# Four layers of normalised spectral mixing with softmax-weighted complex masks

A Trainium2 kernel in raw Bass, and a series of changes to it. Each change is traced through the code, then its result is given.

For each of 4 layers and 11 channels the kernel walks 8 complex mask tiles, numbered t from 0 to 351, and every engine runs its own software pipeline over them. The sync queue loads masks into an eight-slot ring `raw`; the scalar engine squares them and computes inverse magnitudes and exponentials; Pool sums squares, forms `wT` and accumulates over j; the tensor engine transposes and multiplies through the PSUM tensors `QT`, `PA`, `PB` and `X`; Vector applies the masks. A prologue starts the pipeline, and `step` on each engine then works several tiles ahead of t for the early stages. Counting semaphores order the engines; those in `from_one` start at 1, so `past(n)` asks for n finished increments. At each layer start the group statistics and the Gaussian mixing factors are computed, and each channel ends with an inverse transform added to `xall`.

## The inputs

The reference program's inputs, by name, type and shape:

~~~text
x: float32 [8, 8, 11, 384]
L0_conv_knowledge_mask: complex64 [8, 11, 384, 384]
L0_conv_polarization: float32 [8]
L0_conv_gauss_mean: float32 [8]
L0_conv_gauss_std: float32 [8]
L1_conv_knowledge_mask: complex64 [8, 11, 384, 384]
L1_conv_polarization: float32 [8]
L1_conv_gauss_mean: float32 [8]
L1_conv_gauss_std: float32 [8]
L2_conv_knowledge_mask: complex64 [8, 11, 384, 384]
L2_conv_polarization: float32 [8]
L2_conv_gauss_mean: float32 [8]
L2_conv_gauss_std: float32 [8]
L3_conv_knowledge_mask: complex64 [8, 11, 384, 384]
L3_conv_polarization: float32 [8]
L3_conv_gauss_mean: float32 [8]
L3_conv_gauss_std: float32 [8]
~~~

## The kernel

This version passes the check below.

~~~python
import numpy as np
import concourse.bass as bass
import concourse.mybir as mybir
from contextlib import ExitStack
F32 = mybir.dt.float32
ALU = mybir.AluOpType
ACT = mybir.ActivationFunctionType
AX = mybir.AxisListType
B, N, C, S = 8, 8, 11, 384
LAYERS = 4
P = 128
BI = B * N
HALF = S // 2 + 1
REST = HALF - P
SCH = S // P
G, GE = 32, S // 32
TILES = N * C * LAYERS
RAW = 8
PIECE = 2
PIECES = -(-C // PIECE)
AHEAD = 4
SLOT = 256
TINY = 1e-17
GN_EPS = 1e-5
TWO_PI_HI = 6.28125
TWO_PI_LO = 2 * np.pi - 6.28125
ROUND = 12582912.0
COLS = {}
_at = 0
for _name, _n in (("ident", P), ("fold", P), ("samebatch", P), ("rows2", P), ("groupmean", BI),
                  ("pick16", 2 * B), ("spread8", P), ("onehot", N), ("rb", 2 * B), ("ones16", 2 * B)):
    COLS[_name] = (_at, _n)
    _at += _n
NCONST = _at
def constants():
    t = np.zeros((P, NCONST), np.float32)
    def put(name, m):
        a = COLS[name][0]
        t[:m.shape[0], a:a + m.shape[1]] = m
    ri, b, i = np.meshgrid(np.arange(2), np.arange(B), np.arange(N), indexing="ij")
    ri, b, i = ri.ravel(), b.ravel(), i.ravel()
    rb = np.repeat(np.arange(2), B), np.tile(np.arange(B), 2)
    put("ident", np.eye(P))
    put("fold", np.block([[np.eye(BI), -np.eye(BI)], [-np.eye(BI), np.eye(BI)]]))
    put("samebatch", (b[:BI, None] == b[None, :]) * 1.0)
    put("rows2", np.tile(np.eye(BI), (1, 2)))
    put("groupmean", (b[:BI, None] == b[None, :BI]) / (N * C * GE))
    put("pick16", (b[:BI, None] == rb[1][None, :]) * 1.0)
    put("spread8", (np.arange(N)[:, None] == i[None, :]) * 1.0)
    put("onehot", (i[:BI, None] == np.arange(N)[None, :]) * 1.0)
    put("rb", np.eye(2 * B))
    put("ones16", np.ones((1, 2 * B)))
    s = np.arange(S)
    ang = 2 * np.pi * ((s[:, None] * s[None, :]) % S) / S
    dft = np.stack([np.cos(ang), -np.sin(ang)], 1).reshape(SCH, P, 2, S).transpose(1, 0, 2, 3)
    w = np.where((s == 0) | (s == S // 2), 1.0, 2.0)[:, None, None] / (S * N)
    inv = np.stack([np.cos(ang), -np.sin(ang)], 1) * w
    idft = np.zeros((P, 2, 2, S))
    idft[:, 0] = inv[:P]
    idft[P - REST:, 1] = inv[P:HALF]
    f = np.float32
    return (t.astype(f), np.ascontiguousarray(dft.reshape(P, -1)).astype(f),
            np.ascontiguousarray(idft.reshape(P, -1)).astype(f))
def smear_layers(nc, x, masks, pols, means, stds, const_d, dft_d, idft_d, out):
    ctx = ExitStack()
    with ctx:
        def sb(name, *shape):
            return ctx.enter_context(nc.sbuf_tensor(name, list(shape), F32))
        def ps(name, *shape):
            return ctx.enter_context(nc.psum_tensor(name, list(shape), F32))
        def sem(name):
            return ctx.enter_context(nc.semaphore(name))
        raw = sb("raw", P, RAW, SCH, 2 * S)
        squares = sb("squares", P, SCH, 2 * S)
        qsum = sb("qsum", P, SCH, S)
        wT = sb("wT", P, 4, SCH, S)
        expT = sb("expT", P, 2, SCH, S)
        kmax = sb("kmax", P, 4, SCH)
        negk = sb("negk", P, 4, SCH)
        zsum = sb("zsum", P, 4, SCH)
        zinv = sb("zinv", P, SCH)
        En = sb("En", P, 2, 2, SCH, HALF)
        Et = sb("Et", P, 2, 2, SCH, HALF)
        szT = sb("szT", P, 2, SCH, 3 * B)
        szx = sb("szx", P, 2, 3 * BI)
        szrow = sb("szrow", P, 2, HALF)
        prod = sb("prod", P, 2, HALF)
        acc = sb("acc", P, 2, HALF)
        tmrow = sb("tmrow", 2 * B, N, HALF)
        mixB = sb("mixB", 2 * B, N, P)
        mixrow = sb("mixrow", 2 * B, C, N, N)
        sig = sb("sig", P, SCH + 1, 3 * BI)
        sigY = sb("sigY", P, 2, 3 * BI)
        signext = sb("signext", P, SCH + 1, 3 * BI)
        xT = sb("xT", P, SCH, BI)
        xall = sb("xall", BI, C + 2, S)
        xn = sb("xn", P, S)
        scr = sb("scr", P, PIECE, S)
        gsum = sb("gsum", BI, C, G)
        gtmp = scr[0:BI, 0, 0:C * G].rearrange("p (c g) -> p c g", g=G)
        gtot = sb("gtot", P, G)
        vpart = sb("vpart", BI, PIECES, G)
        mean = sb("mean", BI, G)
        rstd = sb("rstd", BI, G)
        dc = sb("dc", BI, C)
        dchot = sb("dchot", BI, C, N)
        nb = scr[:, 1, 0:C * N].rearrange("p (c n) -> p c n", n=N)
        xi = sb("xi", P, C)
        nb16 = sb("nb16", 2 * B, C, N)
        mixcol = sb("mixcol", P, C, N)
        keep = sb("keep", BI, C + 1)
        Yt = sb("Yt", P, 2, P)
        Ytmp = scr[:, 0, 0:2 * P].rearrange("p (k q) -> p k q", k=2)
        cst = sb("cst", P, NCONST)
        dft = sb("dft", P, SCH, 2, S)
        idft = sb("idft", P, 2, 2, S)
        tiny2 = sb("tiny2", P, 1)
        gneps = sb("gneps", P, 1)
        pcol0 = sb("pcol0", N, 3, LAYERS)
        prow0 = sb("prow0", 1, 3, LAYERS, N)
        pcol = sb("pcol", P, 5, LAYERS)
        prow = sb("prow", 2 * B, 5, LAYERS, N)
        ptmp = sb("ptmp", P, 2, LAYERS * N)
        lcol = sb("lcol", P, 3)
        lrow = sb("lrow", 2 * B, 3, N)
        QT = ps("QT", P, SCH, 512)
        PA = ps("PA", P, 1024)
        PB = ps("PB", P, 1024)
        X = ps("X", P, 512)
        def con(name, rows):
            a, n = COLS[name]
            return cst[0:rows, a:a + n]
        ident = con("ident", P)
        SM = X[:, 0:HALF]
        TM = X[0:2 * B, SLOT:SLOT + HALF]
        raw_loaded = [sem(f"raw_loaded{k}") for k in range(RAW)]
        consts_loaded = sem("consts_loaded")
        memset_done = sem("memset_done")
        squares_ready = sem("squares_ready")
        qsum_ready = sem("qsum_ready")
        qT_ready = sem("qT_ready")
        ln_done = sem("ln_done")
        rinv_ready = sem("rinv_ready")
        kmax_done = sem("kmax_done")
        negk_ready = sem("negk_ready")
        exp_ready = sem("exp_ready")
        w_ready = sem("w_ready")
        szT_ready = sem("szT_ready")
        szb_ready = sem("szb_ready")
        szrow_ready = sem("szrow_ready")
        wN_ready = sem("wN_ready")
        rT_ready = sem("rT_ready")
        En_ready = sem("En_ready")
        Et_ready = sem("Et_ready")
        smtm_ready = sem("smtm_ready")
        prod_ready = sem("prod_ready")
        tmrow_ready = sem("tmrow_ready")
        acc_done = sem("acc_done")
        Et_re_ready = sem("Et_re_ready")
        params_read = sem("params_read")
        dve_done = sem("dve_done")
        act_done = sem("act_done")
        params_ready = sem("params_ready")
        trig_in = sem("trig_in")
        trig_out = sem("trig_out")
        gtot_ready = sem("gtot_ready")
        mean_psum = sem("mean_psum")
        mean_ready = sem("mean_ready")
        centred = sem("centred")
        centred_sq = sem("centred_sq")
        vtot_ready = sem("vtot_ready")
        var_psum = sem("var_psum")
        rstd_ready = sem("rstd_ready")
        dchot_ready = sem("dchot_ready")
        nb_psum = sem("nb_psum")
        corr_ready = sem("corr_ready")
        mix_exp = sem("mix_exp")
        mix_ready = sem("mix_ready")
        xn_ready = sem("xn_ready")
        xT_psum = sem("xT_psum")
        xT_ready = sem("xT_ready")
        sig_psum = sem("sig_psum")
        signext_ready = sem("signext_ready")
        sig_ready = sem("sig_ready")
        sigY_ready = sem("sigY_ready")
        y_steps = sem("y_steps")
        mixB_ready = sem("mixB_ready")
        t1_psum = sem("t1_psum")
        ya_psum = sem("ya_psum")
        Yt_ready = sem("Yt_ready")
        y_psum = sem("y_psum")
        x_kept = sem("x_kept")
        pool_gate = sem("pool_gate")
        dve_gate = sem("dve_gate")
        x_final = sem("x_final")
        stored = sem("stored")
        class Tally:
            def __init__(self, per_layer, per_c):
                self.per_layer, self.per_c, self.n, self.base = per_layer, per_c, 0, 0
            def layer(self, l):
                if isinstance(self.base, int):
                    self.start = self.base + self.n
                self.base, self.n = l * (self.per_layer + C * self.per_c) + self.start, 0
            def channel(self, c):
                assert self.n == self.per_layer, (self.n, self.per_layer)
                self.base, self.n = self.base + self.per_layer + c * self.per_c, 0
            def end(self):
                assert self.n == self.per_c, (self.n, self.per_c)
            def next(self):
                self.n += 1
                return self.base + (self.n - 1)
        from_one = (x_kept, szb_ready, y_psum, Et_ready, prod_ready, sig_psum, sig_ready, ya_psum, tmrow_ready,
                    smtm_ready, acc_done, xT_psum, mixB_ready, Yt_ready, t1_psum,
                    x_final)
        def past(n):
            return n + 1
        def wait(eng, s, value):
            if not isinstance(value, int) or value > 0:
                eng.wait_ge(s, value)
        def prologue(step):
            for g in range(-AHEAD, 0):
                step(0, g)
        block = ctx.enter_context(nc.Block())
        @block.sync
        def _(eng):
            def load(l, n, j, t):
                eng.dma_start(raw[:, j % RAW, :, :],
                              masks[l][j, n].rearrange("(m p) f -> p m f", p=P)).then_inc(raw_loaded[j % RAW], 16)
            for s in from_one:
                eng.sem_inc(s, 1)
            load(0, 0, 0, 0)
            eng.dma_start(cst[:, :], const_d).then_inc(consts_loaded, 16)
            eng.dma_start(xall[:, 1:C + 1, :], x.rearrange("b i c s -> (b i) c s")).then_inc(consts_loaded, 16)
            for j in range(1, 4):
                load(0, 0, j, j)
            for k, par in enumerate((pols, means, stds)):
                for l in range(LAYERS):
                    eng.dma_start(pcol0[:, k, l:l + 1], par[l].rearrange("(i o) -> i o", o=1)).then_inc(consts_loaded, 16)
                    eng.dma_start(prow0[:, k, l, :], par[l].rearrange("(o i) -> o i", o=1)).then_inc(consts_loaded, 16)
            eng.dma_start(dft[:, :, :, :].rearrange("p a b s -> p (a b s)"), dft_d).then_inc(consts_loaded, 16)
            eng.dma_start(idft[:, :, :, :].rearrange("p a b s -> p (a b s)"), idft_d).then_inc(consts_loaded, 16)
            for j in range(4, RAW):
                load(0, 0, j, j)
            for l in range(LAYERS):
                with eng.Fori(1 if l == 0 else 0, C) as n:
                    it = n + l * C
                    for j in range(N):
                        eng.wait_ge(Et_ready, past((it - 1) * N + j + 1))
                        load(l, n, j, 0)
            for j in range(AHEAD):
                eng.wait_ge(Et_ready, past(TILES - N + j + 1))
                load(0, 0, j, 0)
            eng.wait_ge(x_final, past((C + 1) * LAYERS))
            eng.dma_start(out.rearrange("b i c s -> (b i) c s"), xall[:, 1:C + 1, :]).then_inc(stored, 16)
            eng.wait_ge(stored, 16)
            for j in range(AHEAD):
                eng.wait_ge(raw_loaded[j], 16 * (TILES // RAW + 1))
        N_CONST_LOADS = 4 + 2 * 3 * LAYERS
        @block.scalar
        def _(eng):
            eng.preload_act_table_set("natural_log_exp_and_others")
            eng.wait_ge(consts_loaded, 16 * N_CONST_LOADS)
            eng.wait_ge(memset_done, 1)
            eng.wait_ge(trig_in, 1)
            eng.activation(pcol[:, 3:5, :], ptmp[:, 0:2, 0:LAYERS], ACT.Sin).then_inc(trig_out, 1)
            eng.wait_ge(trig_in, 2)
            eng.activation(prow[:, 3:5, :, :].rearrange("p a l i -> p a (l i)"), ptmp[0:2 * B, :, :],
                           ACT.Sin).then_inc(trig_out, 1)
            eng.preload_act_table_set("natural_log_exp_and_others")
            def take_squares(t, j):
                eng.wait_ge(raw_loaded[j % RAW], (t - (j % RAW)) * 2 + 16)
                wait(eng, qsum_ready, t)
                eng.activation(squares[:, :, :], raw[:, j % RAW, :, :], ACT.Square).then_inc(squares_ready, 1)
            def inverse_magnitude(t, j):
                eng.wait_ge(qT_ready, t + 1)
                wait(eng, Et_ready, past(t - 3))
                w = wT[:, j % 4, :, :]
                eng.activation(w, QT[:, :, 0:S], ACT.Ln, bias=tiny2[:, 0:1]).then_inc(ln_done, 1)
                eng.wait_ge(ln_done, t + 1)
                eng.activation(w, w, ACT.Exp, scale=-0.5).then_inc(rinv_ready, 1)
            def exponentials(t, j):
                eng.wait_ge(negk_ready, t + 1)
                for k in range(SCH):
                    a = expT[:, j % 2, k, :]
                    e = eng.activation(a, a, ACT.Exp, bias=negk[:, j % 4, k:k + 1], accum_out=zsum[:, j % 4, k:k + 1])
                e.then_inc(exp_ready, 1)
            def rows_of_sz(t, j, c):
                eng.wait_ge(szb_ready, past(t + 1))
                eng.wait_ge(prod_ready, past(t))
                eng.activation(szrow[:, :, :], PA[:, 0:2 * HALF], ACT.Copy,
                               scale=mixcol[:, c, j:j + 1]).then_inc(szrow_ready, 1)
            def step(base, j, c=None):
                t = base + j
                if j + 4 >= 0:
                    take_squares(t + 4, j + 4)
                if c is not None:
                    if j == 4:
                        fetch_x(c[1])
                    if j == 5:
                        fetch_sig(c[1], c[2])
                    rows_of_sz(t, j, c[0])
                if j + 3 >= 0:
                    inverse_magnitude(t + 3, j + 3)
                if j + 2 >= 0:
                    exponentials(t + 2, j + 2)
            def fetch_x(f):
                eng.wait_ge(xT_psum, past(f + 1))
                eng.wait_ge(sig_psum, past(f))
                eng.activation(xT[:, :, :], PA[:, 0:S].rearrange("p (k r) -> p k r", r=P)[:, :, 0:BI],
                               ACT.Copy).then_inc(xT_ready, 1)
            def fetch_sig(f, copies):
                eng.wait_ge(sig_psum, past(f + 1))
                eng.wait_ge(sig_ready, past(copies))
                view = PB[:, 0:(SCH + 1) * 2 * BI].rearrange("p (a b) -> p a b", a=SCH + 1)
                eng.activation(signext[:, :, BI:3 * BI], view, ACT.Copy)
                eng.activation(signext[:, :, 0:BI], view[:, :, BI:2 * BI], ACT.Copy, scale=-1.0).then_inc(signext_ready, 1)
            prologue(step)
            with eng.Fori(0, LAYERS) as l:
                eng.wait_ge(mean_psum, l + 1)
                eng.activation(mean[:, :], PA[0:BI, 0:G], ACT.Copy).then_inc(mean_ready, 1)
                for k in range(PIECES):
                    n = min(PIECE, C - PIECE * k)
                    eng.wait_ge(centred, PIECES * l + k + 1)
                    eng.activation(scr[0:BI, 0:n, :], scr[0:BI, 0:n, :], ACT.Square).then_inc(centred_sq, 1)
                eng.wait_ge(var_psum, l + 1)
                eng.activation(rstd[:, :], PB[0:BI, 0:G], ACT.Ln, bias=gneps[0:BI, 0:1]).then_inc(act_done, 1)
                eng.wait_ge(act_done, 4 * l + 1)
                eng.activation(rstd[:, :], rstd[:, :], ACT.Exp, scale=-0.5).then_inc(rstd_ready, 1)
                eng.wait_ge(corr_ready, l + 1)
                eng.activation(mixcol[:, :, :], mixcol[:, :, :], ACT.Square).then_inc(act_done, 1)
                eng.activation(mixrow[:, :, :, :], mixrow[:, :, :, :], ACT.Square).then_inc(act_done, 1)
                eng.wait_ge(act_done, 4 * l + 3)
                eng.activation(mixcol[:, :, :], mixcol[:, :, :], ACT.Exp, scale=-0.5).then_inc(act_done, 1)
                eng.activation(mixrow[:, :, :, :], mixrow[:, :, :, :], ACT.Exp, scale=-0.5).then_inc(mix_exp, 1)
                fetch_x(l * (C + 1))
                fetch_sig(l * (C + 1), l * C)
                with eng.Fori(0, C) as c:
                    it = l * C + c
                    for j in range(N):
                        if j == 0:
                            eng.wait_ge(mix_ready, l + 1)
                        step(it * N, j, (c, it + l + 1, it + 1))
        @block.gpsimd
        def _(eng):
            eng.wait_ge(consts_loaded, 16 * N_CONST_LOADS)
            def sum_squares(t):
                eng.wait_ge(squares_ready, t + 1)
                wait(eng, qT_ready, t)
                v = squares[:, :, :].rearrange("p m (t r) -> p m t r", r=2)
                eng.tensor_tensor(qsum[:, :, :], v[:, :, :, 0], v[:, :, :, 1], ALU.add).then_inc(qsum_ready, 1)
            def weights(t, j):
                eng.wait_ge(exp_ready, t + 1)
                w = wT[:, j % 4, :, :]
                eng.tensor_tensor(w, w, expT[:, j % 2, :, :], ALU.mult).then_inc(w_ready, 1)
            def sum_over_j(t, j, f):
                eng.wait_ge(prod_ready, past(t + 1))
                if j == 0:
                    eng.wait_ge(ya_psum, past(f + 1))
                    eng.sem_inc(pool_gate, 1)
                    eng.tensor_copy(acc[:, :, :], prod[:, :, :]).then_inc(acc_done, 1)
                else:
                    eng.wait_ge(acc_done, past(t))
                    eng.tensor_tensor(acc[:, :, :], acc[:, :, :], prod[:, :, :], ALU.add).then_inc(acc_done, 1)
            def step(base, j, f=None):
                t = base + j
                if j + 4 >= 0:
                    sum_squares(t + 4)
                if f is not None and j > 0:
                    sum_over_j(t - 1, j - 1, f)
                if j + 2 >= 0:
                    weights(t + 2, j + 2)
            prologue(step)
            with eng.Fori(0, LAYERS) as l:
                with eng.Fori(0, C) as c:
                    it = l * C + c
                    f = it + l
                    for j in range(N):
                        if j == 2:
                            eng.wait_ge(mix_ready, l + 1)
                            eng.wait_ge(t1_psum, past(f + 1))
                            eng.tensor_tensor(
                                mixB[:, :, :].rearrange("p j (r i) -> p j r i", i=N),
                                con("rb", 2 * B).unsqueeze(1).unsqueeze(3).to_broadcast([2 * B, N, 2 * B, N]),
                                mixrow[:, c, :, :].unsqueeze(2).to_broadcast([2 * B, N, 2 * B, N]),
                                ALU.mult).then_inc(mixB_ready, 1)
                        step(it * N, j, f)
                    sum_over_j(it * N + N - 1, N - 1, f)
        @block.tensor
        def _(eng):
            def turn(out, in_):
                k = in_.shape[0]
                return eng.transpose(out, in_, cst[0:k, 0:k])
            eng.wait_ge(consts_loaded, 16 * N_CONST_LOADS)
            eng.matmul(PA[:, 0:3 * LAYERS], con("spread8", N), pcol0[:, :, :], start=True, stop=True)
            eng.matmul(PA[0:2 * B, 64:64 + 3 * LAYERS * N], con("ones16", 1), prow0[:, :, :, :],
                       start=True, stop=True).then_inc(params_ready, 1)
            def rows_of_sz(t):
                eng.wait_ge(szT_ready, t + 1)
                eng.wait_ge(Et_re_ready, t + 1)
                for u in range(2):
                    for k, n in ((0, P), (1, REST)):
                        last = turn(PA[:, u * HALF + k * P:u * HALF + k * P + n], szx[0:n, k, (1 - u) * BI:(3 - u) * BI])
                last.then_inc(szb_ready, 1)
            def transpose_squares(t):
                eng.wait_ge(qsum_ready, t + 1)
                wait(eng, kmax_done, t)
                for k in range(SCH):
                    for m in range(SCH):
                        last = turn(QT[:, k, m * P:(m + 1) * P], qsum[:, m, k * P:(k + 1) * P])
                last.then_inc(qT_ready, 1)
            def transpose_weights(t, j):
                eng.wait_ge(w_ready, t + 1)
                wait(eng, Et_ready, past(t))
                for m in range(SCH):
                    for k, n in ((0, P), (1, REST)):
                        last = turn(PB[:, m * SLOT + k * P:m * SLOT + k * P + n], wT[0:n, j % 4, k, m * P:(m + 1) * P])
                last.then_inc(wN_ready, 1)
            def transpose_raw(t, j, ri):
                if ri == 0:
                    wait(eng, szrow_ready, t)
                else:
                    eng.wait_ge(En_ready, t + 1)
                bank = (PA, PB)[ri]
                v = raw[:, j % RAW, :, :].rearrange("p m (t r) -> p m t r", r=2)
                for k in range(SCH):
                    for m, n in ((0, P), (1, REST)):
                        last = turn(bank[:, k * SLOT + m * P:k * SLOT + m * P + n], v[0:n, m, k * P:(k + 1) * P, ri])
                last.then_inc(rT_ready, 1)
            def products_sm(t, j):
                eng.wait_ge(En_ready, t + 1)
                wait(eng, prod_ready, past(t))
                wait(eng, tmrow_ready, past(t))
                for m in range(SCH):
                    for ri in range(2):
                        eng.matmul(SM, sig[:, m, (1 - ri) * BI:(3 - ri) * BI], En[:, j % 2, ri, m, :],
                                   start=(m == 0 and ri == 0), stop=(m == SCH - 1 and ri == 1))
            def products_tm(t, j):
                eng.wait_ge(Et_ready, past(t + 1))
                for k in range(SCH):
                    for ri in range(2):
                        last = eng.matmul(TM, szT[:, j % 2, k, (1 - ri) * B:(3 - ri) * B], Et[:, j % 2, ri, k, :],
                                          start=(k == 0 and ri == 0), stop=(k == SCH - 1 and ri == 1))
                last.then_inc(smtm_ready, 1)
            def step(base, j, it=None, f=None):
                t = base + j
                if j + 3 >= 0:
                    transpose_squares(t + 3)
                if it is not None:
                    between(t, j, it, f)
                if j + 1 >= 0:
                    transpose_weights(t + 1, j + 1)
                if it is not None:
                    if j == 0:
                        eng.wait_ge(sig_ready, past(it + 1))
                    rows_of_sz(t)
                if j + 1 >= 0:
                    transpose_raw(t + 1, j + 1, 0)
                if it is not None:
                    products_sm(t, j)
                if j + 1 >= 0:
                    transpose_raw(t + 1, j + 1, 1)
                if it is not None:
                    products_tm(t, j)
            def fetch_x(f):
                eng.wait_ge(xn_ready, f + 1)
                for k in range(SCH):
                    last = turn(PA[:, k * P:(k + 1) * P], xn[:, k * P:(k + 1) * P])
                last.then_inc(xT_psum, 1)
            def fetch_sig(f):
                eng.wait_ge(xT_ready, f + 1)
                for m in range(SCH + 1):
                    s0 = m * P if m < SCH else REST
                    for ri in range(2):
                        for k in range(SCH):
                            last = eng.matmul(PB[:, (2 * m + ri) * BI:(2 * m + ri + 1) * BI], dft[:, k, ri, s0:s0 + P],
                                              xT[:, k, :], start=(k == 0), stop=(k == SCH - 1))
                last.then_inc(sig_psum, 1)
            def finish_smears(it):
                eng.wait_ge(Et_re_ready, it * N + 1)
                eng.wait_ge(mixB_ready, past(it))
                eng.wait_ge(tmrow_ready, past(it * N))
                for k, s0 in ((0, 0), (1, REST)):
                    for j in range(N):
                        last = eng.matmul(PA[:, k * P:(k + 1) * P], tmrow[:, j, s0:s0 + P], mixB[:, j, :],
                                          start=(j == 0), stop=(j == N - 1))
                last.then_inc(t1_psum, 1)
                eng.wait_ge(acc_done, past(it * N))
                eng.wait_ge(Et_ready, past(it * N + 1))
                for k, s0 in ((0, 0), (1, REST)):
                    for ri in range(2):
                        a = k * P + ri * BI
                        last = eng.matmul(PB[:, a:a + BI], acc[:, ri, s0:s0 + P], con("fold", P)[:, ri * BI:(ri + 1) * BI],
                                          start=True, stop=True)
                last.then_inc(ya_psum, 1)
            def finish_y(f):
                eng.wait_ge(Yt_ready, past(f + 1))
                for k in range(2):
                    for ri in range(2):
                        last = eng.matmul(PA[0:BI, 0:S], Yt[:, k, ri * BI:(ri + 1) * BI], idft[:, k, ri, :],
                                          start=(k == 0 and ri == 0), stop=(k == 1 and ri == 1))
                last.then_inc(y_psum, 1)
            def between(t, j, it, f):
                if j == 0:
                    eng.wait_ge(signext_ready, f + 1)
                    finish_smears(it)
                    eng.wait_ge(Yt_ready, past(f + 1))
                if j == 2:
                    eng.wait_ge(Et_re_ready, t + 1)
                    finish_y(f)
                    eng.wait_ge(x_final, past(f + 1))
                if j == 4:
                    eng.wait_ge(Et_re_ready, t + 1)
                    fetch_x(f + 1)
                    eng.wait_ge(xT_ready, f + 2)
                if j == 5:
                    eng.wait_ge(Et_ready, past(t + 1))
                    fetch_sig(f + 1)
                    eng.wait_ge(signext_ready, f + 2)
            eng.wait_ge(params_read, 1)
            prologue(step)
            with eng.Fori(0, LAYERS) as l:
                eng.wait_ge(gtot_ready, l + 1)
                eng.wait_ge(Et_re_ready, l * C * N + 1)
                eng.wait_ge(x_final, past(l * (C + 1)))
                eng.matmul(PA[0:BI, 0:G], con("groupmean", P), gtot[:, :], start=True, stop=True).then_inc(mean_psum, 1)
                eng.wait_ge(vtot_ready, l + 1)
                eng.wait_ge(Et_ready, past(l * C * N + 1))
                eng.matmul(PB[0:BI, 0:G], con("groupmean", P), gtot[:, :], start=True, stop=True).then_inc(var_psum, 1)
                eng.wait_ge(dchot_ready, l + 1)
                eng.matmul(PA[:, 0:C * N], con("samebatch", BI), dchot[:, :, :], start=True, stop=True)
                eng.matmul(PA[:, 96:96 + C], con("rows2", BI), dc[:, :], start=True, stop=True)
                eng.matmul(PA[0:2 * B, 128:128 + C * N], con("pick16", BI), dchot[:, :, :],
                           start=True, stop=True).then_inc(nb_psum, 1)
                fetch_x(l * (C + 1))
                fetch_sig(l * (C + 1))
                with eng.Fori(0, C) as c:
                    it = l * C + c
                    for j in range(N):
                        step(it * N, j, it, it + l)
                finish_smears(l * C + C)
                finish_y(l * (C + 1) + C)
        @block.vector
        def _(eng):
            chain = Tally(per_layer=18, per_c=2 * N + 1)
            def then(ins):
                n = chain.next()
                ins.then_inc(dve_done, 1)
                eng.wait_ge(dve_done, n + 1)
            eng.memset(tiny2[:, :], TINY * TINY)
            eng.memset(keep[:, :], 0.0)
            eng.memset(xn[:, :], 0.0)
            eng.memset(gtot[:, :], 0.0)
            eng.memset(xall[:, 0, :], 0.0)
            eng.memset(xall[:, C + 1, :], 0.0)
            for a in (acc, tmrow, mixB, sig):
                eng.memset(a[:, :, :], 0.0)
            eng.memset(gneps[:, :], GN_EPS).then_inc(memset_done, 1)
            eng.wait_ge(memset_done, 1)
            eng.wait_ge(params_ready, 1)
            for k, (src, dst, n, w) in enumerate(((PA[:, 0:3 * LAYERS], pcol[:, 0:3, :], P, LAYERS),
                                                  (PA[0:2 * B, 64:64 + 3 * LAYERS * N],
                                                   prow[:, 0:3, :, :], 2 * B, LAYERS * N))):
                v = dst.rearrange("p a l -> p (a l)") if k == 0 else dst.rearrange("p a l i -> p (a l i)")
                ins = eng.tensor_copy(v, src)
                then(ins)
                pol, std = v[:, 0:w], v[:, 2 * w:3 * w]
                r, turns = ptmp[0:n, 0, 0:w], ptmp[0:n, 1, 0:w]
                then(eng.reciprocal(std, std))
                then(eng.tensor_scalar(turns, pol, 1 / (2 * np.pi), ROUND, ALU.mult, ALU.add))
                then(eng.tensor_scalar(turns, turns, ROUND, None, ALU.subtract))
                then(eng.scalar_tensor_tensor(r, turns, -TWO_PI_HI, pol, ALU.mult, ALU.add))
                then(eng.scalar_tensor_tensor(r, turns, -TWO_PI_LO, r, ALU.mult, ALU.add))
                then(eng.tensor_scalar(r, r, 3.1415925, -3.1415925, ALU.min, ALU.max))
                then(eng.tensor_scalar(turns, r, -1.0, None, ALU.mult))
                then(eng.tensor_tensor(turns, turns, r, ALU.max))
                then(eng.tensor_scalar(turns, turns, -1.0, np.pi / 2, ALU.mult, ALU.add))
                eng.tensor_scalar(turns, turns, 1.0, None, ALU.mult).then_inc(trig_in, 1)
                eng.wait_ge(trig_out, k + 1)
            eng.tensor_copy(zinv[:, 0:1], tiny2[:, :]).then_inc(params_read, 1)
            def magnitudes(t, j):
                eng.wait_ge(rinv_ready, t + 1)
                wait(eng, w_ready, t - 1)
                eng.sem_inc(dve_gate, 1)
                for k in range(SCH):
                    last = eng.tensor_tensor_reduce(expT[:, j % 2, k, :], QT[:, k, 0:S], wT[:, j % 4, k, :], 1.0, 0.0,
                                                    ALU.mult, ALU.max, kmax[:, j % 4, k:k + 1])
                last.then_inc(kmax_done, 1)
                eng.wait_ge(kmax_done, t + 1)
                eng.tensor_scalar(negk[:, j % 4, :], kmax[:, j % 4, :], -1.0, None, ALU.mult).then_inc(negk_ready, 1)
            def scaled_signal(t, j):
                eng.wait_ge(exp_ready, t + 1)
                eng.wait_ge(szb_ready, past(t))
                then(eng.reciprocal(zinv[:, :], zsum[:, j % 4, :]))
                v = sig[:, 0:SCH, :].rearrange("p k (q i) -> p k q i", i=N)[:, :, :, j]
                then(eng.tensor_tensor(szT[:, j % 2, :, :], v, zinv[:, :].unsqueeze(2).to_broadcast([P, SCH, 3 * B]), ALU.mult))
                eng.tensor_copy(szx[:, :, :].rearrange("p k (q i) -> p k q i", i=N),
                                szT[:, j % 2, 0:2, :].unsqueeze(3).to_broadcast([P, 2, 3 * B, N])).then_inc(szT_ready, 1)
            def view(bank):
                return bank[:, 0:SCH * SLOT].rearrange("p (k s) -> p k s", s=SLOT)[:, :, 0:HALF]
            def mask_natural(t, j):
                eng.wait_ge(wN_ready, t + 1)
                wait(eng, smtm_ready, past(t - 1))
                v = raw[:, j % RAW, :, :].rearrange("p m (t r) -> p m t r", r=2)
                eng.scalar_tensor_tensor(En[:, j % 2, 0, :, :], v[:, :, 0:HALF, 0], TINY, view(PB), ALU.add, ALU.mult)
                eng.tensor_tensor(En[:, j % 2, 1, :, :], v[:, :, 0:HALF, 1], view(PB), ALU.mult).then_inc(En_ready, 1)
            def mask_transposed(t, j, ri):
                eng.wait_ge(rT_ready, 2 * t + ri + 1)
                w = wT[:, j % 4, :, 0:HALF]
                if ri == 0:
                    eng.scalar_tensor_tensor(Et[:, j % 2, 0, :, :], view(PA), TINY, w, ALU.add, ALU.mult).then_inc(Et_re_ready, 1)
                else:
                    eng.tensor_tensor(Et[:, j % 2, 1, :, :], view(PB), w, ALU.mult).then_inc(Et_ready, 1)
            def products(t, j):
                eng.wait_ge(smtm_ready, past(t + 1))
                eng.wait_ge(szrow_ready, t + 1)
                wait(eng, acc_done, past(t))
                eng.tensor_tensor(prod[:, :, :], szrow[:, :, :], SM.unsqueeze(1).to_broadcast([P, 2, HALF]),
                                  ALU.mult).then_inc(prod_ready, 1)
                eng.tensor_copy(tmrow[:, j, :], TM).then_inc(tmrow_ready, 1)
            def finish_smears(f):
                eng.wait_ge(t1_psum, past(f + 1))
                t1 = PA[:, 0:2 * P].rearrange("p (k q) -> p k q", k=2)
                for ri in range(2):
                    eng.tensor_tensor(Yt[:, :, ri * BI:(ri + 1) * BI], t1[:, :, ri * BI:(ri + 1) * BI],
                                      sigY[:, :, BI:2 * BI], ALU.mult)
                eng.tensor_tensor(Ytmp[:, :, 0:BI], t1[:, :, BI:2 * BI], sigY[:, :, 0:BI], ALU.mult)
                eng.tensor_tensor(Ytmp[:, :, BI:2 * BI], t1[:, :, 0:BI], sigY[:, :, 2 * BI:3 * BI],
                                  ALU.mult).then_inc(y_steps, 1)
                eng.wait_ge(y_steps, 2 * f + 1)
                eng.tensor_tensor(Yt[:, :, :], Yt[:, :, :], Ytmp[:, :, :], ALU.add).then_inc(y_steps, 1)
                eng.wait_ge(y_steps, 2 * f + 2)
                eng.wait_ge(ya_psum, past(f + 1))
                eng.tensor_tensor(Yt[:, :, :], Yt[:, :, :], PB[:, 0:2 * P].rearrange("p (k q) -> p k q", k=2),
                                  ALU.add).then_inc(Yt_ready, 1)
            def finish_x(f, row):
                eng.wait_ge(y_psum, past(f + 1))
                eng.wait_ge(x_kept, past(f))
                eng.tensor_tensor(xall[:, row, :], xall[:, row, :], PA[0:BI, 0:S], ALU.add).then_inc(x_final, 1)
            def keep_signal(f):
                eng.wait_ge(Yt_ready, past(f))
                eng.sem_inc(dve_gate, 1)
                eng.tensor_copy(sigY[:, :, :], sig[:, 0:SCH + 1:SCH, :]).then_inc(sigY_ready, 1)
            def step(base, j, it=None, f=None, row=None):
                t = base + j
                if it is not None:
                    scaled_signal(t, j)
                    if j > 0:
                        products(t - 1, j - 1)
                    if j == 0:
                        finish_smears(f)
                    if j == 2:
                        finish_x(f, row)
                if j + 1 >= 0:
                    mask_natural(t + 1, j + 1)
                    mask_transposed(t + 1, j + 1, 0)
                if j + 3 >= 0:
                    magnitudes(t + 3, j + 3)
                if j + 1 >= 0:
                    mask_transposed(t + 1, j + 1, 1)
            def fetch(f, c):
                wait(eng, xT_psum, past(f))
                def gv(a):
                    return a.rearrange("p (g e) -> p g e", e=GE)
                def gb(a):
                    return a.unsqueeze(2).to_broadcast([BI, G, GE])
                then(eng.tensor_tensor(gv(xn[0:BI, :]), gv(xall[:, c + 1, :]), gb(mean[:, :]), ALU.subtract))
                eng.tensor_tensor(gv(xn[0:BI, :]), gv(xn[0:BI, :]), gb(rstd[:, :]), ALU.mult).then_inc(xn_ready, 1)
                eng.wait_ge(xn_ready, f + 1)
                eng.scalar_tensor_tensor(xall[:, c + 1, :], xn[0:BI, :], keep[:, :].unsqueeze(2)[:, c, :], xall[:, c + 1, :],
                                         ALU.mult, ALU.add).then_inc(x_kept, 1)
            eng.wait_ge(consts_loaded, 16 * N_CONST_LOADS)
            prologue(step)
            with eng.Fori(0, LAYERS) as l:
                chain.layer(l)
                xg = xall[:, 1:C + 1, :].rearrange("p c (g e) -> p c g e", e=GE)
                then(eng.tensor_reduce(gsum[:, :, :], xg, AX.X, ALU.add))
                eng.tensor_reduce(gtot[0:BI, :], gsum[:, :, :].rearrange("p c g -> p g c"), AX.X, ALU.add).then_inc(gtot_ready, 1)
                eng.wait_ge(mean_ready, l + 1)
                for k in range(PIECES):
                    n = min(PIECE, C - PIECE * k)
                    v = scr[0:BI, 0:n, :].rearrange("p c (g e) -> p c g e", e=GE)
                    eng.tensor_tensor(v, xg[:, PIECE * k:PIECE * k + n, :, :],
                                      mean[:, :].unsqueeze(1).unsqueeze(3).to_broadcast([BI, n, G, GE]),
                                      ALU.subtract).then_inc(centred, 1)
                    eng.wait_ge(centred_sq, PIECES * l + k + 1)
                    then(eng.tensor_reduce(vpart[:, k, :], v.rearrange("p c g e -> p g c e"), AX.XY, ALU.add))
                eng.tensor_reduce(gtot[0:BI, :], vpart[:, :, :].rearrange("p k g -> p g k"), AX.X, ALU.add).then_inc(vtot_ready, 1)
                eng.wait_ge(rstd_ready, l + 1)
                then(eng.scalar_tensor_tensor(gtmp[:, :, :], mean[:, :].unsqueeze(1).to_broadcast([BI, C, G]), -float(GE),
                                              gsum[:, :, :], ALU.mult, ALU.add))
                then(eng.tensor_tensor(gtmp[:, :, :], gtmp[:, :, :], rstd[:, :].unsqueeze(1).to_broadcast([BI, C, G]), ALU.mult))
                then(eng.tensor_reduce(dc[:, :], gtmp[:, :, :], AX.X, ALU.add))
                eng.tensor_tensor(dchot[:, :, :], dc[:, :].unsqueeze(2).to_broadcast([BI, C, N]),
                                  con("onehot", BI).unsqueeze(1).to_broadcast([BI, C, N]), ALU.mult).then_inc(dchot_ready, 1)
                eng.tensor_copy(lcol[:, 0:2], pcol[:, 1:3, l])
                eng.tensor_copy(lcol[:, 2:3], pcol[:, 4:5, l])
                eng.tensor_copy(lrow[:, 0:2, :], prow[:, 1:3, l, :])
                then(eng.tensor_copy(lrow[:, 2:3, :], prow[:, 3:4, l, :]))
                eng.wait_ge(nb_psum, l + 1)
                eng.tensor_copy(nb[:, :, :].rearrange("p c n -> p (c n)"), PA[:, 0:C * N])
                eng.tensor_copy(xi[:, :], PA[:, 96:96 + C])
                then(eng.tensor_copy(nb16[:, :, :].rearrange("p c n -> p (c n)"), PA[0:2 * B, 128:128 + C * N]))
                then(eng.tensor_tensor(mixcol[:, :, :], nb[:, :, :], xi[:, :].unsqueeze(2).to_broadcast([P, C, N]), ALU.mult))
                then(eng.tensor_scalar(mixcol[:, :, :], mixcol[:, :, :], 1.0 / S, lcol[:, 0:1], ALU.mult, ALU.subtract))
                eng.tensor_scalar(mixcol[:, :, :], mixcol[:, :, :], lcol[:, 1:2], None, ALU.mult)
                wait(eng, mixB_ready, past(l * C))
                then(eng.tensor_tensor(mixrow[:, :, :, :], nb16[:, :, :].unsqueeze(3).to_broadcast([2 * B, C, N, N]),
                                       nb16[:, :, :].unsqueeze(2).to_broadcast([2 * B, C, N, N]), ALU.mult))
                mr = mixrow[:, :, :, :].rearrange("p c j i -> p (c j) i")
                def row(k):
                    return lrow[:, k, :].unsqueeze(1).to_broadcast([2 * B, C * N, N])
                then(eng.scalar_tensor_tensor(mr, mr, 1.0 / S, row(0), ALU.mult, ALU.subtract))
                eng.tensor_tensor(mr, mr, row(1), ALU.mult).then_inc(corr_ready, 1)
                eng.wait_ge(act_done, 4 * l + 4)
                eng.wait_ge(mix_exp, l + 1)
                then(eng.tensor_reduce(keep[:, 0:C], mixcol[0:BI, :, :], AX.X, ALU.add))
                eng.tensor_scalar(keep[:, 0:C], keep[:, 0:C], -1.0 / N, 1.0, ALU.mult, ALU.add)
                eng.tensor_scalar(mixcol[:, :, :], mixcol[:, :, :], lcol[:, 2:3], None, ALU.mult)
                eng.tensor_tensor(mr, mr, row(2), ALU.mult).then_inc(mix_ready, 1)
                eng.wait_ge(mix_ready, l + 1)
                fetch(l * (C + 1), 0)
                with eng.Fori(0, C) as c:
                    it = l * C + c
                    chain.channel(c)
                    f = it + l
                    keep_signal(f)
                    eng.wait_ge(sigY_ready, f + 1)
                    eng.wait_ge(signext_ready, f + 1)
                    eng.tensor_copy(sig[:, :, :], signext[:, :, :]).then_inc(sig_ready, 1)
                    eng.wait_ge(sig_ready, past(it + 1))
                    for j in range(N):
                        step(it * N, j, it, f, c)
                        if j == 3:
                            fetch(f + 1, c + 1)
                    products(it * N + N - 1, N - 1)
                    chain.end()
                f = l * (C + 1) + C
                keep_signal(f)
                eng.wait_ge(sigY_ready, f + 1)
                finish_smears(f)
                finish_x(f, C)
                eng.wait_ge(x_final, past(f + 1))
_PARAMS = ("knowledge_mask", "polarization", "gauss_mean", "gauss_std")
def kernel(**inputs):
    import concourse.bacc as _bacc
    from concourse.bass_utils import run_bass_kernel_spmd as _run
    nc = _bacc.Bacc("TRN2", target_bir_lowering=False, num_devices=1)
    arrays = {}
    def give(name, a):
        arrays[name] = np.ascontiguousarray(a)
        return nc.dram_tensor(name, arrays[name].shape, F32, kind="ExternalInput").ap()
    x = give("x", inputs["x"])
    par = {k: [] for k in _PARAMS}
    for l in range(LAYERS):
        for k in _PARAMS:
            a = np.ascontiguousarray(inputs[f"L{l}_conv_{k}"])
            if k == "knowledge_mask":
                a = a.view(np.float32)
            par[k].append(give(f"L{l}_{k}", a))
    tables = [give(n, a) for n, a in zip(("consts_table", "dft_table", "idft_table"), constants())]
    out = nc.dram_tensor("out", (B, N, C, S), F32, kind="ExternalOutput").ap()
    smear_layers(nc, x, *(par[k] for k in _PARAMS), *tables, out)
    r = _run(nc, [arrays], core_ids=[0])
    return r.results[0]["out"]
~~~

## The check

Each version is built for the chip and then run in the instruction-level simulator with its race detector on. The run must end, and the outputs must be finite and agree with the reference within bounds. A version can fail by a data race (a PSUM bank conflict among them), a semaphore race, a deadlock, NaN or inf, wrong values, a read of memory that it has not written, or a refusal by the build. The simulator fills memory that was never written with NaN and refuses most reads of bytes that still belong to an earlier tile.

## Change 1, to the kernel above

~~~diff
--- before.py
+++ after.py
@@ -18,7 +18,7 @@
 RAW = 8
 PIECE = 2
 PIECES = -(-C // PIECE)
-AHEAD = 4
+AHEAD = 5
 SLOT = 256
 TINY = 1e-17
 GN_EPS = 1e-5
@@ -350,8 +350,9 @@
                 eng.tensor_tensor(qsum[:, :, :], v[:, :, :, 0], v[:, :, :, 1], ALU.add).then_inc(qsum_ready, 1)
             def weights(t, j):
                 eng.wait_ge(exp_ready, t + 1)
-                w = wT[:, j % 4, :, :]
-                eng.tensor_tensor(w, w, expT[:, j % 2, :, :], ALU.mult).then_inc(w_ready, 1)
+                w, e = wT[:, j % 4, :, :], expT[:, j % 2, :, :]
+                eng.tensor_tensor(w[:, 0:2, :], w[:, 0:2, :], e[:, 0:2, :], ALU.mult)
+                eng.tensor_tensor(w[:, 2, 0:HALF], w[:, 2, 0:HALF], e[:, 2, 0:HALF], ALU.mult).then_inc(w_ready, 1)
             def sum_over_j(t, j, f):
                 eng.wait_ge(prod_ready, past(t + 1))
                 if j == 0:
@@ -363,10 +364,10 @@
                     eng.tensor_tensor(acc[:, :, :], acc[:, :, :], prod[:, :, :], ALU.add).then_inc(acc_done, 1)
             def step(base, j, f=None):
                 t = base + j
+                if f is not None and j > 0:
+                    sum_over_j(t - 1, j - 1, f)
                 if j + 4 >= 0:
                     sum_squares(t + 4)
-                if f is not None and j > 0:
-                    sum_over_j(t - 1, j - 1, f)
                 if j + 2 >= 0:
                     weights(t + 2, j + 2)
             prologue(step)
@@ -447,17 +448,16 @@
                     transpose_squares(t + 3)
                 if it is not None:
                     between(t, j, it, f)
-                if j + 1 >= 0:
-                    transpose_weights(t + 1, j + 1)
                 if it is not None:
                     if j == 0:
                         eng.wait_ge(sig_ready, past(it + 1))
                     rows_of_sz(t)
                 if j + 1 >= 0:
-                    transpose_raw(t + 1, j + 1, 0)
+                    transpose_weights(t + 1, j + 1)
                 if it is not None:
                     products_sm(t, j)
                 if j + 1 >= 0:
+                    transpose_raw(t + 1, j + 1, 0)
                     transpose_raw(t + 1, j + 1, 1)
                 if it is not None:
                     products_tm(t, j)
@@ -643,20 +643,21 @@
             def step(base, j, it=None, f=None, row=None):
                 t = base + j
                 if it is not None:
-                    scaled_signal(t, j)
                     if j > 0:
                         products(t - 1, j - 1)
                     if j == 0:
+                        scaled_signal(t, j)
                         finish_smears(f)
                     if j == 2:
                         finish_x(f, row)
                 if j + 1 >= 0:
                     mask_natural(t + 1, j + 1)
                     mask_transposed(t + 1, j + 1, 0)
+                    mask_transposed(t + 1, j + 1, 1)
+                if it is not None and j < N - 1:
+                    scaled_signal(t + 1, j + 1)
                 if j + 3 >= 0:
                     magnitudes(t + 3, j + 3)
-                if j + 1 >= 0:
-                    mask_transposed(t + 1, j + 1, 1)
             def fetch(f, c):
                 wait(eng, xT_psum, past(f))
                 def gv(a):
~~~

The change raises `AHEAD` to 5, splits `weights` into two multiplies that stop at `HALF` in chunk 2, reorders steps on Pool and the tensor engine, and issues `scaled_signal` one tile earlier on Vector. Two things are to be checked: whether every `wT` element read later has been multiplied by `expT`, and whether the earlier `scaled_signal` overwrites `szx` and `szT` only after their readers finish.

`transpose_weights` reads `wT` only in chunks 0 and 1, over all 384 columns; `mask_transposed` reads columns 0 to 192 of all three chunks. The first multiply covers chunks 0 and 1 whole, the second columns 0 to 192 of chunk 2, and `w_ready` hangs on the second. The Trainium skill's "GPSIMD Engine Reference" says a core starts the next instruction once its share of the last is finished, so one increment covers both. The rest of chunk 2 has no reader before `inverse_magnitude` rewrites the slot.

`scaled_signal(t + 1, j + 1)` awaits `szb_ready` at t + 2; less the starting 1, `rows_of_sz` is done for tiles 0 to t, so `szx` is free. Its half of `szT` was last read by `products_tm(t - 1)`, and `mask_natural(t + 1, j + 1)`, earlier in the step, awaits `smtm_ready` at t + 1, which counts that tile.

The tensor engine issues `rows_of_sz(t)` before `transpose_weights(t + 1)`, so no circle closes. The fifth prologue step fails every guard.

Verdict: it passes the check.

Result: the version passed the check.

## Change 2, on top of change 1

~~~diff
--- before.py
+++ after.py
@@ -291,18 +291,17 @@
                                scale=mixcol[:, c, j:j + 1]).then_inc(szrow_ready, 1)
             def step(base, j, c=None):
                 t = base + j
-                if j + 4 >= 0:
-                    take_squares(t + 4, j + 4)
                 if c is not None:
                     if j == 4:
                         fetch_x(c[1])
                     if j == 5:
                         fetch_sig(c[1], c[2])
                     rows_of_sz(t, j, c[0])
+                if j + 2 >= 0:
+                    exponentials(t + 2, j + 2)
                 if j + 3 >= 0:
                     inverse_magnitude(t + 3, j + 3)
-                if j + 2 >= 0:
-                    exponentials(t + 2, j + 2)
+                take_squares(t + 5, j + 5)
             def fetch_x(f):
                 eng.wait_ge(xT_psum, past(f + 1))
                 eng.wait_ge(sig_psum, past(f))
@@ -350,9 +349,8 @@
                 eng.tensor_tensor(qsum[:, :, :], v[:, :, :, 0], v[:, :, :, 1], ALU.add).then_inc(qsum_ready, 1)
             def weights(t, j):
                 eng.wait_ge(exp_ready, t + 1)
-                w, e = wT[:, j % 4, :, :], expT[:, j % 2, :, :]
-                eng.tensor_tensor(w[:, 0:2, :], w[:, 0:2, :], e[:, 0:2, :], ALU.mult)
-                eng.tensor_tensor(w[:, 2, 0:HALF], w[:, 2, 0:HALF], e[:, 2, 0:HALF], ALU.mult).then_inc(w_ready, 1)
+                w = wT[:, j % 4, :, :]
+                eng.tensor_tensor(w, w, expT[:, j % 2, :, :], ALU.mult).then_inc(w_ready, 1)
             def sum_over_j(t, j, f):
                 eng.wait_ge(prod_ready, past(t + 1))
                 if j == 0:
~~~

The change moves `take_squares` to the end of the scalar engine's `step` for tile `t + 5`, puts `exponentials` before `inverse_magnitude`, and restores the single full multiply in `weights`. Two things are to be checked: whether the `qsum_ready` wait at the step's end depends on no later scalar instruction, and whether `AHEAD` loads cover the tiles that `take_squares` reads past `TILES`.

In scalar step t, `take_squares(t + 5, j + 5)` awaits `qsum_ready` at t + 5, raised by `sum_squares(t + 4)` in Pool's step t. That sum needs `squares_ready` at t + 5, from the end of scalar step t - 1, and `qT_ready` at t + 4, from `transpose_squares(t + 3)`, first in tensor step t. Pool's preceding `sum_over_j` needs `products(t - 1, j - 1)`, whose `szrow_ready` and `smtm_ready` come from step t - 1 of the scalar and tensor engines. No producer stands behind the wait. `exponentials(t + 2, j + 2)` needs `magnitudes` of tile t + 2, fed by `inverse_magnitude` in scalar step t - 1, so the swapped pair holds too.

The prologue squares tiles 0 to 4 and the loop 5 to 356, so five tiles lie past `TILES`, in slots 0 to 4. Tile 356 awaits `raw_loaded[4]` at 352 * 2 + 16 = 720. Slot 4 gets 1 + 43 + 1 loads, the last from `range(AHEAD)`, and 45 * 16 = 720. That load waits for `Et_ready` of tile 348, the slot's previous tile. The full multiply covers every element of `wT`.

Verdict: it passes the check.

Result: the version passed the check.

## Change 3, on top of change 1

~~~diff
--- before.py
+++ after.py
@@ -291,18 +291,17 @@
                                scale=mixcol[:, c, j:j + 1]).then_inc(szrow_ready, 1)
             def step(base, j, c=None):
                 t = base + j
-                if j + 4 >= 0:
-                    take_squares(t + 4, j + 4)
                 if c is not None:
                     if j == 4:
                         fetch_x(c[1])
                     if j == 5:
                         fetch_sig(c[1], c[2])
                     rows_of_sz(t, j, c[0])
+                if j + 2 >= 0:
+                    exponentials(t + 2, j + 2)
                 if j + 3 >= 0:
                     inverse_magnitude(t + 3, j + 3)
-                if j + 2 >= 0:
-                    exponentials(t + 2, j + 2)
+                take_squares(t + 5, j + 5)
             def fetch_x(f):
                 eng.wait_ge(xT_psum, past(f + 1))
                 eng.wait_ge(sig_psum, past(f))
~~~

The change moves `take_squares` to the end of the scalar engine's `step`, one tile further ahead and without its guard, and runs `exponentials` before `inverse_magnitude`. Two things are to be checked: whether `prologue` squares each tile from 0 exactly once and in order, and whether Pool, running `sum_over_j` before `sum_squares`, can always raise `qsum_ready` to the value `take_squares` awaits.

`prologue` runs `step(0, g)` for g from -5 to -1, and each ends in `take_squares(t + 5, j + 5)`: tiles 0, 1, 2, 3, 4. The smallest index is 0, so no guard is needed, and the loop continues with 5 to 356, each once. After tile n `squares_ready` is n + 1, which is what `sum_squares` awaits for n. Slot 4's last wait, 352 * 2 + 16 = 720, is met by 1 + 43 + 1 loads of 16.

In Pool's step t `sum_over_j` comes first. It needs `products(t - 1, j - 1)`, which opens Vector step t and rests on `szrow_ready` from scalar step t - 1 and `smtm_ready` from tensor step t - 1. At `j == 1` it also needs `ya_psum`, issued by the tensor engine at `j == 0`. Then `sum_squares(t + 4)` needs `squares_ready` at t + 5, from the end of scalar step t - 1, and `qT_ready` at t + 4, from the opening of tensor step t.

Nothing in that chain waits for a scalar instruction after `take_squares(t + 5, j + 5)`, so `qsum_ready` reaches t + 5. `exponentials(t + 2, j + 2)` awaits `negk_ready`, which rests on `rinv_ready` from scalar step t - 1.

Verdict: it passes the check.

Result: the version passed the check.

## Change 4, to the kernel above

~~~diff
--- before.py
+++ after.py
@@ -501,7 +501,6 @@
                 last.then_inc(y_psum, 1)
             def between(t, j, it, f):
                 if j == 0:
-                    eng.wait_ge(signext_ready, f + 1)
                     finish_smears(it)
                     eng.wait_ge(Yt_ready, past(f + 1))
                 if j == 2:
@@ -511,7 +510,6 @@
                 if j == 4:
                     eng.wait_ge(Et_re_ready, t + 1)
                     fetch_x(f + 1)
-                    eng.wait_ge(xT_ready, f + 2)
                 if j == 5:
                     eng.wait_ge(Et_ready, past(t + 1))
                     fetch_sig(f + 1)
@@ -533,6 +531,7 @@
                            start=True, stop=True).then_inc(nb_psum, 1)
                 fetch_x(l * (C + 1))
                 fetch_sig(l * (C + 1))
+                eng.wait_ge(signext_ready, l * (C + 1) + 1)
                 with eng.Fori(0, C) as c:
                     it = l * C + c
                     for j in range(N):
~~~

The change removes the tensor engine's `signext_ready` wait at `j == 0` and its `xT_ready` wait at `j == 4`, and adds a `signext_ready` wait before the channel loop. Two things are to be checked: whether the remaining `signext_ready` waits protect `PB` before each `finish_smears`, and whether the scalar read of `PA` in `fetch_x` is ordered before `rows_of_sz` writes `PA`.

The scalar engine reads `PB` in `fetch_sig` and then raises `signext_ready`. At `j == 5` of a channel with number f the tensor engine still runs `eng.wait_ge(signext_ready, f + 2)`, which is the value the removed line asked for at `j == 0` of the next channel. For the first channel of a layer, f + 1 equals `l * (C + 1) + 1`, the added wait. That read of `PB` is therefore over before each `finish_smears`.

At `j == 4` `fetch_x(f + 1)` on the tensor engine transposes `xn` into `PA` and raises `xT_psum`. Only then does the scalar `fetch_x` read `PA[:, 0:S]` into `xT`. The tensor engine goes on to `transpose_weights(t + 1, j + 1)`, which writes `PB`, and to `rows_of_sz(t)`, which writes `PA`.

`rows_of_sz(t)` awaits `szT_ready` and `Et_re_ready` at t + 1, both raised by Vector for tile t without waiting for this scalar read. The `w_ready` wait before it rests on `exponentials` from scalar step t - 1, ahead of the read. `xT_ready` is next awaited at `j == 5`, in `fetch_sig(f + 1)`, after the write. The scalar read and the tensor write of `PA` are unordered, a data race.

Verdict: it fails with a data race.

Result: the version failed with a data race.

~~~text
PsumBankConflict: PSUM bank conflict (core 0): PE WRITE(PA) and the earlier Activation READ(PA) both use PSUM bank 3, partitions 0-31, and nothing orders them: the earlier instruction is Activation instruction #64 and engine PE is only synchronized with Activation instructions through #62. Two engines may not access one 2048-byte PSUM bank within the same 32-partition quadrant at the same time, reads included and whether or not their bytes overlap (here partitions 0-127 on Activation and 0-127 on PE): the bank is one single-ported RAM per partition and the hardware does not arbitrate. On trn2 the NEFF runs to completion and NRT reports TRAINIUM_NC_ERROR_TYPE_PSUM_COLLISION (NRT_EXEC_COMPLETED_WITH_ERR, code 1004), a colliding read can return corrupted data and a colliding Activation or DVE write is mostly dropped; measured for every pairing of a PE write, an Activation read or write and a DVE read or write in one block, clean across quadrants and across banks. Order the two with a semaphore wait, or put them on different banks. (neuron-cc's scheduler fences such pairs, in a pass concourse does not run; Tile serializes the accesses to each PSUM bank.)
[cut]
~~~

## Change 5, to the kernel above

~~~diff
--- before.py
+++ after.py
@@ -454,7 +454,7 @@
                         eng.wait_ge(sig_ready, past(it + 1))
                     rows_of_sz(t)
                 if j + 1 >= 0:
-                    transpose_raw(t + 1, j + 1, 0)
+                    transpose_weights(t + 1, j + 1)
                 if it is not None:
                     products_sm(t, j)
                 if j + 1 >= 0:
~~~

The change replaces `transpose_raw(t + 1, j + 1, 0)` in the tensor engine's `step` with a second call of `transpose_weights(t + 1, j + 1)`. Two things are to be checked: whether `wN_ready` still tells `mask_natural` that `PB` is complete and will not be rewritten during its read, and whether `rT_ready` and the contents of `PA` meet what `mask_transposed` expects.

In the prologue `step(0, -1)` the tensor engine now calls `transpose_weights(0, 0)` twice. Both write `PB` and raise `wN_ready`, to 1 and then 2. Vector's `mask_natural(0, 0)` awaits `wN_ready` at 1, so the first call releases its two reads of `view(PB)`.

The second call awaits `w_ready` at 1 and `Et_ready` at `past(0)`, which is 1 and was set by the sync queue's opening increments. The first call passed both, so the rewrite goes on with no wait for `En_ready`, which marks the end of Vector's reads. A tensor write and a Vector read of the same banks are unordered: a data race on `PB`. On the chip that is a bank collision, harmful though the rewritten values are equal.

`rT_ready` now gains one increment per tile, from the `ri` 1 call, and the real part never reaches `PA`. `mask_transposed(0, 0, 1)` awaits 2 and holds Vector in its prologue, while the tensor engine stops at `gtot_ready`, which Vector raises later: a deadlock. `mask_natural(0, 0)` precedes both `mask_transposed` calls on Vector, so the race on `PB` is met first.

Verdict: it fails with a data race.

Result: the version failed with a data race.

~~~text
PsumBankConflict: PSUM bank conflict (core 0): DVE READ(PB) and the earlier PE WRITE(PB) both use PSUM bank 5, partitions 0-31, and nothing orders them: the earlier instruction is PE instruction #39 and engine DVE is only synchronized with PE instructions through #35. Two engines may not access one 2048-byte PSUM bank within the same 32-partition quadrant at the same time, reads included and whether or not their bytes overlap (here partitions 0-127 on PE and 0-127 on DVE): the bank is one single-ported RAM per partition and the hardware does not arbitrate. On trn2 the NEFF runs to completion and NRT reports TRAINIUM_NC_ERROR_TYPE_PSUM_COLLISION (NRT_EXEC_COMPLETED_WITH_ERR, code 1004), a colliding read can return corrupted data and a colliding Activation or DVE write is mostly dropped; measured for every pairing of a PE write, an Activation read or write and a DVE read or write in one block, clean across quadrants and across banks. Order the two with a semaphore wait, or put them on different banks. (neuron-cc's scheduler fences such pairs, in a pass concourse does not run; Tile serializes the accesses to each PSUM bank.)
[cut]
~~~
